# A change to a kernel

A Trainium2 kernel in Tile. Each change is traced through the code before it is run; then its result is given, and at the end why.

## The inputs

From the reference program:

~~~python
kernel_name = 'mk_conv_preact_d2_conv_nchw512_8a238e'
~~~

The reference program's inputs, by name, type and shape:

~~~text
x: float32 [8, 512, 32, 32]
L0_conv_cv1_w: float32 [512, 512, 1, 1]
L0_conv_cv1_bn: float32 [4, 512]
L0_conv_cv2_w: float32 [512, 1024, 1, 1]
L0_conv_cv2_bn: float32 [4, 512]
L0_conv_m_cv1_w: float32 [2, 256, 256, 3, 3]
L0_conv_m_cv1_bn: float32 [2, 4, 256]
L0_conv_m_qkv_w: float32 [2, 768, 256, 1, 1]
L0_conv_m_rw: float32 [2, 1, 4, 64, 1, 32]
L0_conv_m_rh: float32 [2, 1, 4, 64, 32, 1]
L0_conv_m_cv2_w: float32 [2, 256, 256, 1, 1]
L0_conv_m_cv2_bn: float32 [2, 4, 256]
L1_conv_conv: float32 [512, 512, 1, 1]
L1_conv_S: float32 [512, 16]
L1_conv_T: float32 [512, 16]
~~~

## The kernel

This version passes the check below.

~~~python
from contextlib import ExitStack
import concourse.bass as bass
import concourse.tile as tile
from concourse import mybir
from concourse.bass import ts
from concourse.masks import make_identity
from concourse._compat import with_exitstack
F32 = mybir.dt.float32
AF = mybir.ActivationFunctionType
ALU = mybir.AluOpType
AX = mybir.AxisListType
PSUM = bass.MemoryType.PSUM
IN_ORDER = mybir.DependencyInfo(mybir.DependencyClass.NoSync, mybir.DependencyReason.DATA)
P = 128
NB = 8
CT = 4
IT = 2
F = 32
HW = F * F
HALF = 512
NBLK = 2
HD = 64
NG = 16
KT = 8
NGR = 17
BN_CV1, BN_CV2, BN_M1, BN_M2, BN_ALL = 0, 4, 8, 12, 16
@with_exitstack
def conv_preact_kernel(ctx: ExitStack, tc: tile.TileContext, x, cv1, cv2, mcv1, qkv, mcv2, bn, rw, rh, conv, s_in, t_in, out):
    nc = tc.nc
    stt = nc.vector.scalar_tensor_tensor
    def pool(name, bufs, **kw):
        return ctx.enter_context(tc.tile_pool(name=name, bufs=bufs, **kw))
    const = pool("const", 1)
    dram = pool("dram", 1, space=bass.MemoryType.DRAM)
    small = pool("small", 2)
    qp = pool("qp", 2)
    kp_ = pool("kvp", 3)
    stp = pool("stp", 10)
    one = pool("one", 1)
    wp = pool("wp", 4)
    gx = pool("gx", 4)
    wm = pool("wm", 1)
    gy = pool("gy", 4)
    gr = pool("gr", 2)
    tp = pool("tp", 3)
    wt = pool("wt", 3)
    ps_m = pool("ps_m", 1, space=PSUM)
    ps_o = pool("ps_o", 1, space=PSUM)
    ps_f = pool("ps_f", 5, space=PSUM)
    def pair(p, tag, name):
        return p.tile([P, 2, HALF], F32, tag=tag, name=name)
    def bank(name):
        return ps_f.tile([P, HALF], F32, tag="bank", name=name)
    def half_tile(name):
        return tp.tile([P, HALF], F32, tag="t", name=name)
    def flat(t):
        return t.rearrange("p a b -> p (a b)")
    def load(dst, src):
        nc.sync.dma_start(out=dst, in_=src)
    def weights(name, shape, src):
        t = wp.tile([P, *shape], F32, tag="w", name=name)
        load(t, src)
        return t
    bn_sb = const.tile([P, 4, BN_ALL], F32, name="bn_sb")
    s_sb = const.tile([P, 2, CT, NG], F32, name="s_sb")
    rw_sb = const.tile([P, NBLK, IT, F], F32, name="rw_sb")
    rh_sb = const.tile([P, NBLK, IT, F], F32, name="rh_sb")
    w_m1 = [[dram.tile([P, IT, IT, 3, P], F32, name=f"w_m1_{i}_{r}") for r in range(6)] for i in range(NBLK)]
    w_l1 = [dram.tile([P, CT, 256], F32, name=f"w_l1_{c}") for c in range(2)]
    r_dram = [dram.tile([P, IT, HW], F32, name=f"r_{i}") for i in range(NBLK)]
    y_dram = [[dram.tile([P, IT, HW], F32, name=f"y_{n}_{j}") for j in range(4)] for n in range(NB)]
    x2_dram = [dram.tile([P, 2, CT, HALF], F32, name=f"x2_{n}") for n in range(NB)]
    ident = const.tile([P, P], F32, name="ident")
    make_identity(nc, ident)
    ones = const.tile([P, P], F32, name="ones")
    nc.gpsimd.memset(ones, 1.0)
    mhalf = const.tile([P, BN_ALL], F32, name="mhalf")
    nc.gpsimd.memset(mhalf, -0.5)
    gmat = const.tile([P, P], F32, name="gmat")
    nc.gpsimd.memset(gmat, 1.0 / 16.0)
    g3 = gmat.rearrange("p (g e) -> p g e", e=16)
    nc.gpsimd.affine_select(out=g3, in_=g3, pattern=[[-16, 8], [0, 16]], compare_op=ALU.is_ge, fill=0.0, base=0, channel_multiplier=1)
    nc.gpsimd.affine_select(out=g3, in_=g3, pattern=[[16, 8], [0, 16]], compare_op=ALU.is_ge, fill=0.0, base=15, channel_multiplier=-1)
    ybuf = const.tile([P, IT, F + 4, F], F32, name="ybuf")
    nc.vector.memset(ybuf, 0.0)
    planes = [const.tile([P, NGR, F + 2], F32, name=f"plane{j}") for j in range(4)]
    for t in planes:
        nc.gpsimd.memset(t, 0.0)
    plane_count = [0]
    def y_rows(c, h):
        return ybuf[:, c, 1 + 16 * h : 17 + 16 * h].rearrange("p r x -> p (r x)")
    bn_s = const.tile([P, BN_ALL], F32, name="bn_s")
    bn_b = const.tile([P, BN_ALL], F32, name="bn_b")
    def bn_silu(dst, src, col):
        nc.scalar.activation(dst, src, AF.Silu, bias=bn_b[:, col : col + 1], scale=bn_s[:, col : col + 1])
    class GroupNorm:
        def __init__(self, name):
            self.name = name
            self.st = small.tile([P, CT, 2, 6], F32, tag="st", bufs=3, name=f"st_{name}")
        def stats(self, k, h, src):
            nc.vector.bn_stats(self.st[:, k, h], src)
        def mean(self):
            self.mv = small.tile([P, CT, 2], F32, tag="mv", name=f"mv_{self.name}")
            for k in range(CT):
                nc.vector.bn_aggr(self.mv[:, k], self.st[:, k].rearrange("p h s -> p (h s)"))
            ps = bank(f"gm_{self.name}")
            nc.tensor.matmul(ps[:, :CT], gmat, self.mv[:, :, 0], start=True, stop=True)
            self.gm = small.tile([P, CT], F32, tag="gm", name=f"gms_{self.name}")
            nc.vector.tensor_copy(self.gm, ps[:, :CT])
            self.d = small.tile([P, CT], F32, tag="gd", name=f"gd_{self.name}")
            nc.vector.tensor_tensor(self.d, self.mv[:, :, 0], self.gm, ALU.subtract)
            nc.vector.tensor_tensor(self.d, self.d, self.d, ALU.mult)
            nc.vector.tensor_tensor(self.d, self.d, self.mv[:, :, 1], ALU.add)
        def var(self):
            ps = bank(f"gv_{self.name}")
            nc.tensor.matmul(ps[:, :CT], gmat, self.d, start=True, stop=True)
            v = small.tile([P, CT], F32, tag="gv", name=f"gvs_{self.name}")
            nc.vector.tensor_scalar_add(v, ps[:, :CT], 1e-5)
            self.rstd = small.tile([P, CT], F32, tag="gr", bufs=3, name=f"gr_{self.name}")
            nc.gpsimd.tensor_tensor(self.rstd, v, mhalf[:, :CT], ALU.pow)
            self.off = small.tile([P, CT], F32, tag="go", bufs=3, name=f"go_{self.name}")
            stt(self.off, self.gm, -1.0, self.rstd, ALU.mult, ALU.mult)
        def apply(self, k, dst, src):
            nc.scalar.activation(dst, src, AF.Identity, bias=self.off[:, k : k + 1], scale=self.rstd[:, k : k + 1])
    class Whole(float):
        pass
    def accumulate(ps, terms):
        for n, (w, moving) in enumerate(terms):
            nc.tensor.matmul(ps, w, moving, start=(n == 0), stop=(n == len(terms) - 1))
            if n % 2 and n < len(terms) - 1:
                yield 1.72
        return Whole(1.72)
    turn = []
    def in_turn(instruction):
        if turn:
            tc.add_manual_dep(instruction.ins, turn.pop().ins.name, IN_ORDER, reason="order of VectorE")
        turn.append(instruction)
    def act_turn(instruction):
        if act_last:
            tc.add_manual_dep(instruction.ins, act_last.pop().ins.name, IN_ORDER, reason="order of ScalarE")
        act_last.append(instruction)
    act_last = []
    def pe_turn(instruction):
        if pe_last:
            tc.add_manual_dep(instruction.ins, pe_last.pop().ins.name, IN_ORDER, reason="order of TensorE")
        pe_last.append(instruction)
    pe_last = []
    class Spread:
        def __init__(self, ops, delay, gap):
            self.ops, self.done = ops, 0
            for n in range(len(ops)):
                clock.at(delay + gap * n, lambda n=n: self.upto(n + 1))
        def upto(self, n):
            while self.done < n:
                self.done += 1
                in_turn(self.ops[self.done - 1]())
    class Image:
        def __init__(self, n):
            self.n = n
        def load_x(self, h):
            tiles = []
            for kp in range(2):
                t = pair(gx, "gx", f"x_{self.n}_{h}_{kp}")
                load(t, x[self.n, kp, :, :, ts(h, HALF)])
                tiles.append(t)
            return tiles
        def measure_x(self):
            self.gn0 = GroupNorm(f"a{self.n}")
            for h in range(2):
                for kp, t in enumerate(self.load_x(h)):
                    for k in range(2):
                        self.gn0.stats(2 * kp + k, h, t[:, k])
        def norm_x(self, tiles, k=None):
            for k in range(CT) if k is None else (k,):
                t = tiles[k // 2][:, k % 2]
                self.gn0.apply(k, t, t)
        def conv1(self, h, tiles, order=(1, 0)):
            n = self.n
            for cp in order:
                w = weights(f"w_cv1_{n}_{h}_{cp}", (CT, 256), cv1[cp])
                for co in range(IT):
                    ps = bank(f"cv1_{n}_{cp}_{co}_{h}")
                    us = yield from accumulate(ps, [(w[:, k, ts(co, P)], tiles[k // 2][:, k % 2]) for k in range(CT)])
                    t = half_tile(f"y0_{n}_{cp}_{co}_{h}")
                    bn_silu(t, ps, BN_CV1 + IT * cp + co)
                    load(y_dram[n][cp][:, co, ts(h, HALF)], t)
                    yield us
        def load_y(self):
            assert self.halves == 2
            for c in range(IT):
                load(ybuf[:, c, 1 : F + 1].rearrange("p r x -> p (r x)"), y_dram[self.n][1][:, c])
        def transform(self, i, delay, gap):
            name = f"{self.n}_{i}"
            groups = ybuf.rearrange("p c r x -> p (c r x)").rearrange("p (g r x) -> p g r x", r=4, x=F)
            d = self.d = [groups[:, 0:NGR, r] for r in range(4)] + [groups[:, 1 : NGR + 1, r] for r in range(2)]
            tt = nc.vector.tensor_tensor
            t = self.t = {}
            def temp(nm):
                t[nm] = wt.tile([P, NGR, F], F32, tag="wt", name=f"{nm}_{name}")
                return t[nm]
            def plane(r):
                plane_count[0] += 1
                t[r] = planes[plane_count[0] % 4]
                return t[r][:, :, 1 : F + 1]
            self.inputs = Spread(
                [
                    lambda: stt(temp("a"), d[2], -4.0, d[4], ALU.mult, ALU.add),
                    lambda: stt(temp("b"), d[1], -4.0, d[3], ALU.mult, ALU.add),
                    lambda: tt(plane(1), t["a"], t["b"], ALU.add),
                    lambda: tt(plane(2), t["a"], t["b"], ALU.subtract),
                    lambda: tt(temp("a2"), d[4], d[2], ALU.subtract),
                    lambda: tt(temp("b2"), d[3], d[1], ALU.subtract),
                    lambda: stt(plane(3), t["b2"], 2.0, t["a2"], ALU.mult, ALU.add),
                    lambda: stt(plane(4), t["b2"], -2.0, t["a2"], ALU.mult, ALU.add),
                ],
                delay,
                gap,
            )
        def conv3(self, i):
            n = self.n
            name = f"{n}_{i}"
            self.inputs.upto(3)
            t, d = self.t, self.d
            def plane():
                plane_count[0] += 1
                return planes[plane_count[0] % 4]
            def inner(u):
                return u[:, :, 1 : F + 1]
            def product(r, u):
                w = weights(f"w_m1_{name}_{r}", (IT, IT, 3, P), w_m1[i][r])
                ps = bank(f"m1_{name}_{r}")
                terms = [(c, dx) for c in range(IT) for dx in range(3)]
                for co in range(IT):
                    for j, (c, dx) in enumerate(terms):
                        nc.tensor.matmul(
                            ps[:, ts(co, 256)].rearrange("p (t x) -> p t x", x=F),
                            w[:, co, c, dx],
                            u[:, 9 * c : 9 * c + 8, dx : dx + F],
                            start=(j == 0),
                            stop=(j == len(terms) - 1),
                        )
                        if j % 3 == 2 and (co, j) != (1, 5):
                            yield 1.33
                self.ps = ps
            z = self.z = qp.tile([P, IT, HW], F32, tag="z", bufs=1, name=f"z_{name}")
            y4 = z.rearrange("p c (t j x) -> p (c t) j x", j=4, x=F)
            y = [y4[:, :, j] for j in range(4)]
            def tx(ap):
                return ap.rearrange("p (g x) -> p g x", x=F)
            mm, ss, dd = (pair(wm, q, f"{q}_{name}") for q in ("mm", "ss", "dd"))
            yield from product(1, t[1])
            nc.scalar.copy(mm[:, 0], self.ps)
            yield 1.33
            self.inputs.upto(4)
            yield from product(2, t[2])
            self.inputs.upto(8)
            a, b = t["a2"], t["b2"]
            nc.vector.tensor_tensor(ss[:, 0], mm[:, 0], self.ps, ALU.add)
            nc.vector.tensor_tensor(dd[:, 0], mm[:, 0], self.ps, ALU.subtract)
            u0, u5 = plane(), plane()
            nc.gpsimd.tensor_tensor(inner(u0), d[0], d[2], ALU.subtract)
            nc.gpsimd.tensor_tensor(inner(u5), d[5], d[3], ALU.subtract)
            in_turn(stt(inner(u0), inner(u0), 4.0, a, ALU.mult, ALU.add))
            in_turn(stt(inner(u5), b, -4.0, inner(u5), ALU.mult, ALU.add))
            yield 1.33
            yield from product(3, t[3])
            nc.scalar.copy(mm[:, 1], self.ps)
            yield 1.33
            yield from product(4, t[4])
            nc.vector.tensor_tensor(ss[:, 1], mm[:, 1], self.ps, ALU.add)
            nc.vector.tensor_tensor(dd[:, 1], mm[:, 1], self.ps, ALU.subtract)
            sums = Spread(
                [
                    lambda: stt(y[2], tx(ss[:, 1]), 4.0, tx(ss[:, 0]), ALU.mult, ALU.add),
                    lambda: nc.vector.tensor_tensor(ss[:, 0], ss[:, 0], ss[:, 1], ALU.add),
                    lambda: stt(y[1], tx(dd[:, 1]), 2.0, tx(dd[:, 0]), ALU.mult, ALU.add),
                    lambda: stt(dd[:, 0], dd[:, 1], 8.0, dd[:, 0], ALU.mult, ALU.add),
                ],
                1.0,
                1.3,
            )
            yield 1.33
            yield from product(0, u0)
            sums.upto(2)
            nc.vector.tensor_tensor(y[0], tx(self.ps), tx(ss[:, 0]), ALU.add)
            yield 1.33
            yield from product(5, u5)
            sums.upto(4)
            nc.vector.tensor_tensor(y[3], tx(self.ps), tx(dd[:, 0]), ALU.add)
            for co in range(IT):
                bn_silu(z[:, co], z[:, co], BN_M1 + IT * i + co)
            yield 1.33
        def project(self, i):
            name = f"{self.n}_{i}"
            z = self.z
            self.q = qp.tile([P, IT, HW], F32, tag="q", name=f"q_{name}")
            self.k, self.v = [], []
            w = weights(f"w_qkv_{name}", (IT, 768), qkv[i])
            for hp in range(IT):
                k = kp_.tile([P, HW], F32, tag="k", name=f"k_{name}_{hp}")
                v = kp_.tile([P, KT, P], F32, tag="v", name=f"v_{name}_{hp}")
                self.k.append(k)
                self.v.append(v)
                load(k, r_dram[i][:, hp])
                for sel in (1, 0):
                    for h in range(2):
                        ps = bank(f"qk_{name}_{hp}_{sel}_{h}")
                        us = yield from accumulate(
                            ps, [(w[:, c, ts(IT * sel + hp, P)], z[:, c, ts(h, HALF)]) for c in range(IT)]
                        )
                        if sel == 0:
                            nc.scalar.mul(self.q[:, hp, ts(h, HALF)], ps, HD**-0.5)
                        else:
                            dst = k[:, ts(h, HALF)]
                            nc.vector.tensor_tensor(dst, ps, dst, ALU.add)
                        yield us
                for j4 in range(2):
                    ps = bank(f"v_{name}_{hp}_{j4}")
                    for j in range(4):
                        for c in range(IT):
                            nc.tensor.matmul(
                                ps[:, ts(j, P)],
                                z[:, c, ts(4 * j4 + j, P)],
                                w[:, c, 512 + P * hp : 512 + P * hp + P],
                                start=(c == 0),
                                stop=(c == IT - 1),
                            )
                    nc.scalar.copy(v[:, 4 * j4 : 4 * j4 + 4].rearrange("p j c -> p (j c)"), ps)
                    yield 0.89
        def conv_m2(self, i):
            n = self.n
            name = f"{n}_{i}"
            w = weights(f"w_m2_{name}", (IT, 256), mcv2[i])
            q = self.q
            for h in range(2):
                res = pair(gr, "gr", f"res_{name}_{h}")
                load(res, y_dram[n][1 + i][:, :, ts(h, HALF)])
                for co in range(IT):
                    ps = bank(f"m2_{name}_{co}_{h}")
                    us = yield from accumulate(ps, [(w[:, c, ts(co, P)], q[:, c, ts(h, HALF)]) for c in range(IT)])
                    t = half_tile(f"m2s_{name}_{co}_{h}")
                    bn_silu(t, ps, BN_M2 + IT * i + co)
                    dst = y_rows(co, h) if i == 0 else res[:, co]
                    nc.vector.tensor_tensor(dst, res[:, co], t, ALU.add)
                    load(y_dram[n][2 + i][:, co, ts(h, HALF)], dst)
                    yield us
        def load_ys(self, h):
            tiles = []
            for j in range(4):
                t = pair(gy, "gy", f"y_{self.n}_{h}_{j}")
                load(t, y_dram[self.n][j][:, :, ts(h, HALF)])
                tiles.append(t)
            return tiles
        def conv2(self, h, ys):
            n = self.n
            if h == 0:
                self.gn1 = GroupNorm(f"b{n}")
            for cp in range(2):
                res = pair(gr, "gr", f"xr_{n}_{h}_{cp}")
                load(res, x[n, cp, :, :, ts(h, HALF)])
                for c in range(2):
                    co = 2 * cp + c
                    w = weights(f"w_cv2_{n}_{h}_{co}", (2 * CT, P), cv2[co])
                    ps = bank(f"cv2_{n}_{h}_{co}")
                    us = yield from accumulate(ps, [(w[:, k], ys[k // 2][:, k % 2]) for k in range(2 * CT)])
                    t = half_tile(f"cv2s_{n}_{h}_{co}")
                    bn_silu(t, ps, BN_CV2 + co)
                    nc.vector.tensor_tensor(res[:, c], res[:, c], t, ALU.add)
                    self.gn1.stats(co, h, res[:, c])
                    if c == 0:
                        yield us
                load(x2_dram[n][:, h, 2 * cp : 2 * cp + 2], res)
                yield us
        def load_x2(self, h):
            tiles = []
            for kp in range(2):
                t = pair(gy, "gy", f"x2_{self.n}_{h}_{kp}")
                load(t, x2_dram[self.n][:, h, 2 * kp : 2 * kp + 2])
                tiles.append(t)
            return tiles
        def norm_x2(self, tiles, k):
            t = tiles[k // 2][:, k % 2]
            self.gn1.apply(k, t, t)
        def last(self, h, xn):
            n = self.n
            for cp in range(2):
                res = pair(gr, "gr", f"x2r_{n}_{h}_{cp}")
                load(res, x2_dram[n][:, h, 2 * cp : 2 * cp + 2])
                w = weights(f"w_l1_{n}_{h}_{cp}", (CT, 256), w_l1[cp])
                for c in range(2):
                    ps = bank(f"l1_{n}_{h}_{2 * cp + c}")
                    us = yield from accumulate(ps, [(w[:, k, ts(c, P)], xn[k // 2][:, k % 2]) for k in range(CT)])
                    nc.vector.tensor_tensor(res[:, c], ps, res[:, c], ALU.add)
                    if c == 0:
                        yield us
                load(out[n, cp, :, :, ts(h, HALF)], res)
                yield us
    class Unit:
        def __init__(self, im, i, hp, half):
            self.name = f"{im.n}_{i}_{hp}_{half}"
            self.im, self.hp, self.half = im, hp, half
            self.st, self.mx = [], None
        def begin(self):
            self.q, self.k, self.v = self.im.q, self.im.k[self.hp], self.im.v[self.hp]
        def logits(self, t):
            if t == 0:
                self.begin()
            lg = [bank(f"lg_{self.name}_{t}_{h}") for h in range(2)]
            for h in range(2):
                r = slice(HD * h, HD * h + HD)
                pe_turn(
                    nc.tensor.matmul(
                        lg[h], self.k[r, ts(t, P)], self.q[r, self.hp, ts(self.half, HALF)], start=True, stop=True
                    )
                )
            st = pair(stp, "st", f"st_{self.name}_{t}")
            self.st.append(st)
            for h in range(2):
                act_turn(nc.scalar.copy(st[:, h], lg[h]))
            if t == 1:
                self.mx = pair(one, "mx", f"mx_{self.name}")
            for h in range(2 if t else 0):
                so_far = self.st[0] if t == 1 else self.mx
                in_turn(nc.vector.tensor_tensor(self.mx[:, h], so_far[:, h], lg[h], ALU.max))
        def top(self):
            self.nm = small.tile([P, 2, 4], F32, tag="nm", name=f"nm_{self.name}")
            for h in range(2):
                mt = bank(f"mt_{self.name}_{h}").rearrange("p (c i) -> p c i", i=P)
                for c in range(4):
                    pe_turn(nc.tensor.transpose(mt[:, c], self.mx[:, h, ts(c, P)], ident))
                nc.vector.tensor_reduce(self.nm[:, h], mt, AX.X, ALU.max, negate=True)
        def spread(self):
            self.mb = pair(ps_m, "mb", f"mb_{self.name}")
            for h in range(2):
                for c in range(4):
                    pe_turn(
                        nc.tensor.transpose(self.mb[:, h, ts(c, P)], self.nm[:, h, c : c + 1].to_broadcast([P, P]), ident)
                    )
        def soften(self, t):
            st = flat(self.st[t])
            in_turn(nc.vector.tensor_tensor(st, st, flat(self.mb), ALU.add))
        def exponent(self, t):
            st = flat(self.st[t])
            act_turn(nc.scalar.activation(st, st, AF.Exp))
            if t == 1:
                self.acc = pair(one, "acc", f"sum_{self.name}")
            for j in range(4 if t else 0):
                part = slice(256 * j, 256 * j + 256)
                so_far = self.st[0] if t == 1 else self.acc
                nc.gpsimd.tensor_tensor(flat(self.acc)[:, part], flat(so_far)[:, part], st[:, part], ALU.add)
        def values(self, t):
            if t == 0:
                self.po = ps_o.tile([P, HALF], F32, tag="po", name=f"po_{self.name}")
            for h in range(2):
                pe_turn(
                    nc.tensor.matmul(
                        self.po[HD * h : HD * h + HD],
                        self.v[:, t, ts(h, HD)],
                        self.st[t][:, h],
                        start=(t == 0),
                        stop=(t == KT - 1),
                    )
                )
        def finish(self):
            den = bank(f"den_{self.name}")
            for h in range(2):
                pe_turn(
                    nc.tensor.matmul(den[HD * h : HD * h + HD], ones[:, :HD], self.acc[:, h], start=True, stop=True)
                )
            self.rb = half_tile(f"rb_{self.name}")
            nc.scalar.copy(self.rb, den)
        def divide(self, part):
            r = ts(part, HALF // 2)
            nc.vector.reciprocal(self.rb[:, r], self.rb[:, r])
            q = self.q[:, self.hp, ts(self.half, HALF)]
            nc.vector.tensor_tensor(q[:, r], self.po[:, r], self.rb[:, r], ALU.mult)
    def small_parameters():
        nc.scalar.dma_start(out=s_sb[:, 0], in_=s_in)
        nc.scalar.dma_start(out=s_sb[:, 1], in_=t_in)
        nc.scalar.dma_start(out=bn_sb, in_=bn)
        nc.scalar.dma_start(out=rw_sb, in_=rw)
        nc.scalar.dma_start(out=rh_sb, in_=rh)
        nc.vector.tensor_scalar_add(bn_b, bn_sb[:, 3], 1e-3)
        nc.gpsimd.tensor_tensor(bn_s, bn_b, mhalf, ALU.pow)
        nc.vector.tensor_tensor(bn_s, bn_s, bn_sb[:, 0], ALU.mult)
        nc.vector.tensor_tensor(bn_b, bn_sb[:, 2], bn_s, ALU.mult)
        nc.vector.tensor_tensor(bn_b, bn_sb[:, 1], bn_b, ALU.subtract)
    def positions(i):
        for hp in range(IT):
            t = pair(stp, "st", f"r_{i}_{hp}")
            nc.gpsimd.tensor_tensor(
                flat(t).rearrange("p (r c) -> p r c", c=F),
                rw_sb[:, i, hp].unsqueeze(1).to_broadcast([P, F, F]),
                rh_sb[:, i, hp].unsqueeze(2).to_broadcast([P, F, F]),
                ALU.add,
            )
            load(r_dram[i][:, hp], flat(t))
    def transform_weights(i):
        for co in range(IT):
            def piece(nm):
                return flat(pair(stp, "st", f"{nm}_{i}_{co}"))[:, : IT * 3 * P]
            w0, w1, w2 = (piece(f"raw{dy}") for dy in range(3))
            for dy, t in enumerate((w0, w1, w2)):
                load(t, mcv1[i, co, dy])
            a, e, g1, c, f, g3 = (piece(nm) for nm in ("ga", "ge", "g1", "gc", "gf", "g3"))
            nc.scalar.mul(a, w1, 1.0 / 6.0)
            nc.gpsimd.tensor_tensor(e, w0, w2, ALU.add)
            stt(g1, e, -1.0 / 6.0, a, ALU.mult, ALU.subtract)
            stt(e, e, -1.0 / 6.0, a, ALU.mult, ALU.add)
            nc.scalar.mul(a, w0, 0.25)
            nc.scalar.mul(c, w1, 1.0 / 12.0)
            stt(f, w0, 0.25, w2, ALU.mult, ALU.add)
            stt(g3, f, 1.0 / 6.0, c, ALU.mult, ALU.add)
            stt(f, f, 1.0 / 6.0, c, ALU.mult, ALU.subtract)
            for r, t in enumerate((a, g1, e, g3, f, w2)):
                load(w_m1[i][r][:, co].rearrange("p c t o -> p (c t o)"), t)
    table_results = []
    def tables():
        scr = flat(pair(gr, "gr", "scr")).rearrange("p (a k g) -> p a k g", a=8, g=NG)
        gi = scr[:, 0]
        gi_i = scr[:, 7].bitcast(mybir.dt.int32)
        nc.gpsimd.iota(gi_i, pattern=[[0, 2 * CT], [1, NG]], base=-NG, channel_multiplier=0)
        nc.vector.tensor_copy(gi, gi_i)
        full = [P, 2 * CT, NG]
        sc = s_sb.rearrange("p a k g -> p (a k) g")
        cols = small.tile([P, 4, 2 * CT], F32, tag="cols", bufs=1, name="cols")
        top, rsum, gain, idx = (cols[:, j] for j in range(4))
        def wide(v):
            return v.unsqueeze(2).to_broadcast(full)
        e, oh, lower = scr[:, 1], scr[:, 2], scr[:, 3]
        nc.vector.tensor_reduce(top, sc, AX.X, ALU.max)
        nc.vector.tensor_tensor(e, sc, wide(top), ALU.subtract)
        nc.scalar.activation(e, e, AF.Exp)
        nc.vector.tensor_reduce(rsum, e, AX.X, ALU.add)
        nc.vector.reciprocal(rsum, rsum)
        nc.vector.tensor_tensor(e, e, wide(rsum), ALU.mult)
        nc.vector.tensor_reduce(gain, e, AX.X, ALU.max)
        nc.vector.tensor_tensor(oh, e, wide(gain), ALU.is_equal)
        nc.vector.tensor_tensor(oh, oh, gi, ALU.mult)
        nc.vector.tensor_reduce(idx, oh, AX.X, ALU.min)
        nc.vector.tensor_tensor(oh, gi, wide(idx), ALU.is_equal)
        nc.vector.tensor_tensor(lower, gi, wide(idx), ALU.is_gt)
        pre = scr[:, 4]
        nc.vector.tensor_reduce(pre[:, 0], lower[:, CT:].rearrange("p c g -> p g c"), AX.X, ALU.add)
        for k in range(1, CT):
            nc.vector.tensor_tensor(pre[:, k], pre[:, k - 1], oh[:, CT + k - 1], ALU.add)
        yield
        oht = pair(gr, "gr", "oht")[:NG]
        for a in range(2):
            ps = bank(f"oht_{a}")
            for k in range(CT):
                nc.tensor.transpose(ps[:NG, ts(k, P)], oh[:, CT * a + k], ident)
            nc.vector.tensor_copy(oht[:, a], ps[:NG])
        tri = small.tile([P, P], F32, tag="tri", bufs=1, name="tri")
        nc.gpsimd.affine_select(
            out=tri, in_=ones, pattern=[[1, P]], compare_op=ALU.is_gt, fill=0.0, base=0, channel_multiplier=-1
        )
        rank = small.tile([P, CT], F32, tag="rank", bufs=1, name="rank")
        ps = bank("rank").rearrange("p (k g) -> p k g", g=NG)[:, :CT]
        nc.tensor.matmul(ps, ones, pre[:, :CT], start=True, stop=False)
        nc.tensor.matmul(ps, tri, oh[:, CT:], start=False, stop=True)
        nc.vector.tensor_tensor(e[:, :CT], ps, oh[:, CT:], ALU.mult)
        nc.vector.tensor_reduce(rank, e[:, :CT], AX.X, ALU.add)
        table_results.extend((gain, oht, rank))
        yield
    def last_weights(gain, oht, rank):
        weff = [pair(stp, "st", f"weff_{j}") for j in range(2)]
        for j in range(2):
            load(weff[j], conv[:, 2 * j : 2 * j + 2])
        yield
        for k in range(CT):
            ps = bank(f"mask_{k}")
            nc.tensor.matmul(ps, oht[:, 1, ts(k, P)], oht[:, 0], start=True, stop=True)
            wk = weff[k // 2][:, k % 2]
            stt(wk, wk, gain[:, CT + k : CT + k + 1], ps, ALU.mult, ALU.mult)
        yield
        io = pair(stp, "st", "io")
        io_i = io[:, 1].bitcast(mybir.dt.int32)
        nc.gpsimd.iota(io_i, pattern=[[1, HALF]], base=0, channel_multiplier=0)
        nc.vector.tensor_copy(io[:, 0], io_i)
        perm = [pair(stp, "st", f"perm_{j}") for j in range(2)]
        for k in range(CT):
            nc.vector.tensor_scalar(perm[k // 2][:, k % 2], io[:, 0], rank[:, k : k + 1], None, ALU.is_equal)
        yield
        w1 = [pair(stp, "st", f"w1_{j}") for j in range(2)]
        for o in range(CT):
            ps = bank(f"w1_{o}")
            for k in range(CT):
                nc.tensor.matmul(
                    ps, perm[k // 2][:, k % 2, ts(o, P)], weff[k // 2][:, k % 2], start=(k == 0), stop=(k == CT - 1)
                )
            nc.vector.tensor_copy(w1[o // 2][:, o % 2], ps)
            if o % 2:
                yield
        for i in range(CT):
            ps = bank(f"w2_{i}")
            for k in range(CT):
                nc.tensor.matmul(
                    ps, w1[k // 2][:, k % 2, ts(i, P)], perm[k // 2][:, k % 2], start=(k == 0), stop=(k == CT - 1)
                )
            t = half_tile(f"wl_{i}")
            nc.vector.tensor_scalar(t, ps, gain[:, i : i + 1], None, ALU.mult)
            for c in range(2):
                load(w_l1[c][:, i], t[:, ts(c, 256)])
    images = [Image(n) for n in range(NB)]
    slots = []
    for p in range(0, NB, 2):
        slots += [(images[p], 0), (images[p + 1], 0), (images[p], 1), (images[p + 1], 1)]
    units = [Unit(im, i, hp, half) for im, i in slots for hp in range(IT) for half in range(2)]
    class Clock:
        def __init__(self):
            self.now, self.due = 0.0, []
        def at(self, delay, f):
            self.due.append((self.now + delay, f))
        def tick(self, us):
            self.now += us
            while self.due and min(d for d, _ in self.due) <= self.now:
                j = min(range(len(self.due)), key=lambda j: self.due[j][0])
                self.due.pop(j)[1]()
        def run(self, g):
            for us in g:
                self.tick(us)
        def flush(self):
            for _, f in sorted(self.due, key=lambda d: d[0]):
                f()
            self.due.clear()
    clock = Clock()
    class Item:
        def __init__(self):
            self.ready = 0.0
            self.tiles = None
            self.past = set()
        def blocked(self):
            return False
        def early(self):
            pass
        def setup(self):
            pass
    class First(Item):
        def __init__(self, im, h):
            super().__init__()
            self.im, self.h = im, h
        def early(self):
            if self.h == 0:
                self.im.measure_x()
                clock.at(12.0, self.im.gn0.mean)
                clock.at(16.0, self.im.gn0.var)
                self.im.normed = clock.now + 16.0
        def setup(self):
            self.tiles = self.im.load_x(self.h)
            wait = max(5.0, self.im.normed + 0.5 - clock.now)
            for k in range(CT):
                clock.at(wait + 2.0 * k, lambda k=k: self.im.norm_x(self.tiles, k))
            self.ready = clock.now + wait + 8.0
        def body(self):
            yield from self.im.conv1(self.h, self.tiles)
            self.im.halves = self.h + 1
    class Second(Item):
        def __init__(self, im, h):
            super().__init__()
            self.im, self.h = im, h
        def setup(self):
            self.tiles = self.im.load_ys(self.h)
            self.ready = clock.now + 6.0
        def body(self):
            yield from self.im.conv2(self.h, self.tiles)
            if self.h == 1:
                mean, var = (11.0, 16.0) if self.im.n < NB - 1 else (5.0, 8.0)
                clock.at(mean, self.im.gn1.mean)
                clock.at(var, self.im.gn1.var)
                self.im.normed = clock.now + var
                self.im.measured = True
                bg.prepare()
    class Last(Item):
        def __init__(self, im, h):
            super().__init__()
            self.im, self.h = im, h
        def blocked(self):
            return not hasattr(self.im, "measured")
        def setup(self):
            self.tiles = self.im.load_x2(self.h)
            wait = max(5.0, self.im.normed + 0.5 - clock.now)
            for k in range(CT):
                clock.at(wait + 2.0 * k, lambda k=k: self.im.norm_x2(self.tiles, k))
            self.ready = clock.now + wait + 8.0
        def body(self):
            return self.im.last(self.h, self.tiles)
    class Background:
        def __init__(self):
            self.items, self.cur, self.prepared, self.begun = [], None, 0, 0
            self.first = 0
            self.over = 0.0
        def add(self, *items):
            self.items += items
        def prepare(self):
            for j, stage in ((self.first + 1, "early"), (self.first, "early"), (self.first, "setup")):
                if j < len(self.items):
                    it = self.items[j]
                    if stage not in it.past and not (stage == "setup" and it.blocked()):
                        it.past.add(stage)
                        getattr(it, stage)()
        def take(self, us, force=False, wait=False):
            us, self.over = us - self.over, 0.0
            done, cost = 0.0, Whole()
            while done < us or not isinstance(cost, Whole):
                if self.cur is None:
                    self.prepare()
                    if self.first == len(self.items):
                        return
                    it = self.items[self.first]
                    if "setup" not in it.past or (clock.now < it.ready and not force):
                        if not wait:
                            return
                        done += 0.5
                        yield Whole(0.5)
                        continue
                    if clock.now < it.ready:
                        clock.flush()
                    self.first += 1
                    self.cur = (it, it.body())
                    self.prepare()
                it, g = self.cur
                cost = next(g, None)
                if cost is None:
                    self.cur, cost = None, Whole()
                    continue
                done += cost
                yield cost
            self.over = done - us
    bg = Background()
    def call(f, *a):
        f(*a)
        return
        yield
    def finishing(im):
        bg.add(Second(im, 0), Second(im, 1), held.pop(), Last(im, 0))
        held.append(Last(im, 1))
        bg.prepare()
    def slot_filler(s):
        prev = slots[s - 1] if s else (None, 0)
        nxt = slots[s + 1] if s + 1 < len(slots) else (None, 0)
        todo, needed = [], 0.0
        def add(us, g):
            nonlocal needed
            todo.append((us, g))
            needed += us
        im, i = nxt
        add(8.0, bg.take(8.0))
        if im and i == 1:
            add(7.0, im.conv_m2(0))
            add(0.0, call(im.transform, 1, 2.0, 3.3))
            add(9.0, bg.take(9.0))
        products = im.conv3(i) if im else iter(())
        if prev[1] == 1:
            if im:
                add(21.3, (us for _, us in zip(range(16), products)))
            add(7.0, prev[0].conv_m2(1))
            add(0.0, call(lambda: finishing(prev[0])))
        if im:
            add(10.7 if prev[1] == 1 else 32.0, products)
            add(7.0, bg.take(7.0))
        if im:
            add(21.0, im.project(i))
        if s + 2 < len(slots) and slots[s + 2][1] == 0:
            add(0.0, call(slots[s + 2][0].load_y))
            add(0.0, call(slots[s + 2][0].transform, 0, 8.0, 3.3))
        rest = SHARE - needed if im else 70.0
        if rest > 0:
            todo.append((rest, bg.take(rest, wait=True)))
        total = sum(c for c, _ in todo)
        return needed, total, todo
    SHARE = 103.0
    small_parameters()
    def start(im, pool_, tag):
        n = im.n
        im.gn0 = GroupNorm(f"a{n}")
        tiles = {}
        for h in range(2):
            for kp in range(2):
                t = tiles[h, kp] = pair(pool_, tag, f"x_{n}_{h}_{kp}")
                load(t, x[n, kp, :, :, ts(h, HALF)])
                for k in range(2):
                    im.gn0.stats(2 * kp + k, h, t[:, k])
        return tiles
    def start_norm(im, tiles):
        for h in range(2):
            im.norm_x([tiles[h, kp] for kp in range(2)])
    def start_conv(im, tiles, w):
        n = im.n
        for cp in (1, 0):
            for h in range(2):
                for co in range(IT):
                    ps = bank(f"cv1_{n}_{cp}_{co}_{h}")
                    terms = [(w[cp][:, k, ts(co, P)], tiles[h, k // 2][:, k % 2]) for k in range(CT)]
                    us = yield from accumulate(ps, terms)
                    t = half_tile(f"y0_{n}_{cp}_{co}_{h}")
                    bn_silu(t, ps, BN_CV1 + IT * cp + co)
                    load(y_dram[n][cp][:, co, ts(h, HALF)], t)
                    yield us
        im.halves = 2
    first, second = images[:2]
    tiles = start(first, gx, "gx")
    w = [weights(f"w_cv1_{cp}", (CT, 256), cv1[cp]) for cp in (1, 0)][::-1]
    first.gn0.mean()
    first.gn0.var()
    start_norm(first, tiles)
    tiles2 = start(second, gy, "gy")
    clock.at(5.0, second.gn0.mean)
    clock.at(9.0, second.gn0.var)
    clock.at(11.0, lambda: start_norm(second, tiles2))
    clock.at(12.0, lambda: transform_weights(0))
    ranks = tables()
    clock.at(14.0, lambda: next(ranks))
    clock.at(26.0, lambda: next(ranks))
    clock.run(start_conv(first, tiles, w))
    first.load_y()
    bg.add(*(First(m, h) for m in images[2:] for h in range(2)))
    held = [bg.items.pop()]
    clock.run(start_conv(second, tiles2, w))
    positions(0)
    bg.prepare()
    first.transform(0, 0.0, 0.0)
    side = last_weights(*table_results)
    for n, us in enumerate(first.conv3(0)):
        clock.tick(us)
        if n % 3 == 0:
            next(side, None)
    for _ in side:
        pass
    transform_weights(1)
    positions(1)
    clock.run(bg.take(7.0, force=True))
    clock.run(first.project(0))
    second.load_y()
    second.transform(0, 8.0, 1.3)
    for t in range(0, KT, 2):
        units[0].logits(t)
        units[0].logits(t + 1)
        clock.run(bg.take(6.8))
    before = None
    for s in range(len(slots)):
        needed, total, todo = slot_filler(s)
        state = {"done": 0.0}
        def filler():
            for us, g in todo:
                start = state["done"]
                for cost in g:
                    clock.tick(cost)
                    state["done"] += cost
                    yield
                state["done"] = max(state["done"], start + us)
        fill = filler()
        def advance(share):
            goal = max(share * total, min(1.0, share / 0.74) * needed + 0.1)
            while state["done"] < goal:
                if next(fill, "end") == "end":
                    break
        steps = 4 * (KT + 2)
        for j in range(4):
            u = units[4 * s + j]
            nxt = units[4 * s + j + 1] if 4 * s + j + 1 < len(units) else None
            base = j * (KT + 2)
            advance((base + 0.7) / steps)
            u.top()
            clock.tick(0.9)
            advance((base + 1.4) / steps)
            u.spread()
            clock.tick(0.9)
            advance((base + 2) / steps)
            for t in range(0, KT, 2):
                if before and t == 0:
                    before.finish()
                    clock.tick(0.9)
                u.soften(t)
                u.soften(t + 1)
                if t:
                    u.exponent(t)
                lag = u if t else before
                if lag:
                    lag.values((t - 2) % KT)
                    lag.values((t - 1) % KT)
                    clock.tick(2.0)
                if before and t == 0:
                    before.divide(0)
                    before.divide(1)
                if nxt:
                    nxt.logits(t)
                    nxt.logits(t + 1)
                    clock.tick(2.0)
                if not t:
                    u.exponent(t)
                u.exponent(t + 1)
                advance((base + 4 + t) / steps)
            before = u
        for _ in fill:
            pass
    before.finish()
    before.values(KT - 2)
    before.values(KT - 1)
    before.divide(0)
    before.divide(1)
    im = images[NB - 1]
    clock.run(bg.take(7.0, force=True))
    clock.run(im.conv_m2(1))
    finishing(im)
    bg.add(*held)
    clock.run(bg.take(1e3, force=True))
def kernel(**inputs):
    import numpy as np
    import concourse.bacc as bacc
    from concourse.bass_utils import run_bass_kernel_spmd
    a = {k: np.asarray(v) for k, v in inputs.items()}
    def tiled(w):
        w = w.reshape(*w.shape[:-2], -1, P, w.shape[-1])
        return np.swapaxes(w, -3, -2)
    def bn_cols(p):
        return p.reshape(4, -1, P).transpose(2, 0, 1)
    def halves(w):
        return w.reshape(P, -1, 2, 256).transpose(2, 0, 1, 3)
    m1, m2 = a["L0_conv_m_cv1_bn"], a["L0_conv_m_cv2_bn"]
    bns = [a["L0_conv_cv1_bn"], a["L0_conv_cv2_bn"], *m1, *m2]
    taps = a["L0_conv_m_cv1_w"].reshape(NBLK, IT, P, IT, P, 3, 3).transpose(0, 1, 5, 4, 3, 6, 2)
    arrays = {
        "x": a["x"].reshape(NB, 2, 2, P, HW).transpose(0, 1, 3, 2, 4),
        "cv1": halves(tiled(a["L0_conv_cv1_w"][:, :, 0, 0].T)),
        "cv2": a["L0_conv_cv2_w"][:, :, 0, 0].reshape(CT, P, 2 * CT, P).transpose(0, 3, 2, 1),
        "mcv1": taps.reshape(NBLK, IT, 3, P, IT * 3 * P),
        "qkv": tiled(a["L0_conv_m_qkv_w"][:, :, :, 0, 0].transpose(0, 2, 1)),
        "mcv2": tiled(a["L0_conv_m_cv2_w"][:, :, :, 0, 0].transpose(0, 2, 1)),
        "bn": np.concatenate([bn_cols(p) for p in bns], axis=2),
        "rw": a["L0_conv_m_rw"].reshape(NBLK, IT, P, F).transpose(2, 0, 1, 3),
        "rh": a["L0_conv_m_rh"].reshape(NBLK, IT, P, F).transpose(2, 0, 1, 3),
        "conv": tiled(a["L1_conv_conv"][:, :, 0, 0]),
        "s": tiled(a["L1_conv_S"]),
        "t": tiled(a["L1_conv_T"]),
    }
    nc = bacc.Bacc("TRN2", target_bir_lowering=False, num_devices=1)
    given, args = {}, []
    for name, v in arrays.items():
        v = np.ascontiguousarray(v)
        given[f"in_{name}"] = v
        args.append(nc.dram_tensor(f"in_{name}", v.shape, mybir.dt.from_np(v.dtype), kind="ExternalInput").ap())
    args.append(nc.dram_tensor("out_0", (NB, 2, P, 2, HW), F32, kind="ExternalOutput").ap())
    with tile.TileContext(nc) as tc:
        conv_preact_kernel(tc, *args)
    r = run_bass_kernel_spmd(nc, [given], core_ids=[0])
    return r.results[0]["out_0"].transpose(0, 1, 3, 2, 4).reshape(NB, 512, F, F)
~~~

## The check

Each version is built for the chip and then run in the instruction-level simulator with its race detector on. The run must end, and the outputs must be finite and agree with the reference within bounds. A version can fail by a data race, a semaphore race, a deadlock, NaN or inf, wrong values, a read of memory that it has not written, or a refusal by the build. The simulator fills memory that was never written with NaN and refuses most reads of bytes that still belong to an earlier tile. Tile gives a tile its slot at its first write; tiles of one tag take their slots in the order in which the code first writes them, while other ready work may be reordered; a deadlock over slots is found when the kernel is built.

## Change 1, to the kernel above

~~~diff
--- before.py
+++ after.py
@@ -121,7 +121,9 @@
             self.off = small.tile([P, CT], F32, tag="go", bufs=3, name=f"go_{self.name}")
             stt(self.off, self.gm, -1.0, self.rstd, ALU.mult, ALU.mult)
         def apply(self, k, dst, src):
-            nc.scalar.activation(dst, src, AF.Identity, bias=self.off[:, k : k + 1], scale=self.rstd[:, k : k + 1])
+            return nc.scalar.activation(
+                dst, src, AF.Identity, bias=self.off[:, k : k + 1], scale=self.rstd[:, k : k + 1]
+            )
     class Whole(float):
         pass
     def accumulate(ps, terms):
@@ -154,6 +156,18 @@
             while self.done < n:
                 self.done += 1
                 in_turn(self.ops[self.done - 1]())
+    class Later:
+        def __init__(self, delay):
+            self.delay, self.waiting = delay, []
+        def add(self, f):
+            self.waiting.append(f)
+            clock.at(self.delay, lambda: self.upto(f))
+        def upto(self, f):
+            while f in self.waiting:
+                self.waiting.pop(0)()
+        def flush(self):
+            if self.waiting:
+                self.upto(self.waiting[-1])
     class Image:
         def __init__(self, n):
             self.n = n
@@ -171,9 +185,11 @@
                     for k in range(2):
                         self.gn0.stats(2 * kp + k, h, t[:, k])
         def norm_x(self, tiles, k=None):
-            for k in range(CT) if k is None else (k,):
-                t = tiles[k // 2][:, k % 2]
-                self.gn0.apply(k, t, t)
+            for j in range(CT) if k is None else (k,):
+                t = tiles[j // 2][:, j % 2]
+                a = self.gn0.apply(j, t, t)
+                if k is not None:
+                    act_turn(a)
         def conv1(self, h, tiles, order=(1, 0)):
             n = self.n
             for cp in order:
@@ -332,6 +348,7 @@
             name = f"{n}_{i}"
             w = weights(f"w_m2_{name}", (IT, 256), mcv2[i])
             q = self.q
+            later = Later(2.0)
             for h in range(2):
                 res = pair(gr, "gr", f"res_{name}_{h}")
                 load(res, y_dram[n][1 + i][:, :, ts(h, HALF)])
@@ -341,8 +358,12 @@
                     t = half_tile(f"m2s_{name}_{co}_{h}")
                     bn_silu(t, ps, BN_M2 + IT * i + co)
                     dst = y_rows(co, h) if i == 0 else res[:, co]
-                    nc.vector.tensor_tensor(dst, res[:, co], t, ALU.add)
-                    load(y_dram[n][2 + i][:, co, ts(h, HALF)], dst)
+                    def add(h=h, co=co, dst=dst, src=res[:, co], t=t):
+                        in_turn(nc.vector.tensor_tensor(dst, src, t, ALU.add))
+                        load(y_dram[n][2 + i][:, co, ts(h, HALF)], dst)
+                    later.add(add)
+                    if (h, co) == (1, IT - 1):
+                        later.flush()
                     yield us
         def load_ys(self, h):
             tiles = []
@@ -355,6 +376,7 @@
             n = self.n
             if h == 0:
                 self.gn1 = GroupNorm(f"b{n}")
+            later = Later(3.0)
             for cp in range(2):
                 res = pair(gr, "gr", f"xr_{n}_{h}_{cp}")
                 load(res, x[n, cp, :, :, ts(h, HALF)])
@@ -365,12 +387,15 @@
                     us = yield from accumulate(ps, [(w[:, k], ys[k // 2][:, k % 2]) for k in range(2 * CT)])
                     t = half_tile(f"cv2s_{n}_{h}_{co}")
                     bn_silu(t, ps, BN_CV2 + co)
-                    nc.vector.tensor_tensor(res[:, c], res[:, c], t, ALU.add)
-                    self.gn1.stats(co, h, res[:, c])
-                    if c == 0:
-                        yield us
-                load(x2_dram[n][:, h, 2 * cp : 2 * cp + 2], res)
-                yield us
+                    def add(cp=cp, c=c, co=co, res=res, t=t):
+                        in_turn(nc.vector.tensor_tensor(res[:, c], res[:, c], t, ALU.add))
+                        self.gn1.stats(co, h, res[:, c])
+                        if c == 1:
+                            load(x2_dram[n][:, h, 2 * cp : 2 * cp + 2], res)
+                    later.add(add)
+                    if (cp, c) == (1, 1):
+                        later.flush()
+                    yield us
         def load_x2(self, h):
             tiles = []
             for kp in range(2):
@@ -380,7 +405,7 @@
             return tiles
         def norm_x2(self, tiles, k):
             t = tiles[k // 2][:, k % 2]
-            self.gn1.apply(k, t, t)
+            act_turn(self.gn1.apply(k, t, t))
         def last(self, h, xn):
             n = self.n
             for cp in range(2):
@@ -444,6 +469,10 @@
             act_turn(nc.scalar.activation(st, st, AF.Exp))
             if t == 1:
                 self.acc = pair(one, "acc", f"sum_{self.name}")
+            if t and self is units[-1]:
+                so_far = self.st[0] if t == 1 else self.acc
+                in_turn(nc.vector.tensor_tensor(flat(self.acc), flat(so_far), st, ALU.add))
+                return
             for j in range(4 if t else 0):
                 part = slice(256 * j, 256 * j + 256)
                 so_far = self.st[0] if t == 1 else self.acc
~~~

### Trace

1. The hunks in order.
 - `apply` now returns its ScalarE activation.
 - A class `Later` holds closures, fired by `clock.at` or flushed.
 - `norm_x` with a given `k` puts the activation in `act_turn`. It touches `gx` tiles (4 slots).
 - `conv_m2` defers add and store by 2.0 and puts the add in `in_turn`. It touches `gr` (2 slots), `t` (3 slots), `ybuf` and `y_dram`.
 - `conv2` defers add, stats and store by 3.0. It touches `gr`, `t`, `gn1.st` and `x2_dram`.
 - `norm_x2` puts the activation in `act_turn`. It touches `gy` tiles (4 slots).
 - `exponent` for `units[-1]` accumulates `acc` on VectorE in one instruction, in `in_turn`.

2. `Later`: can a closure run twice or never? `upto(f)` pops only `while f in self.waiting`, so a clock entry left after a flush does nothing. Order stays first in, first out. Both users flush after the last `later.add`. The closures bind `h, co, dst, src, t` or `cp, c, co, res, t` by default arguments; the `h` of `conv2` is a fixed parameter.

3. `conv_m2`: are consumers emitted before the deferred writes? The last bank is (h, co) = (1, 1). It adds, flushes, then yields. `im.transform(1, ...)` is a later `todo` entry, so the `ybuf` writes precede it. `finishing` follows `conv_m2(1)` likewise, so the `y_dram` stores come before `load_ys`. Those orders survive.

4. `t` slots: can the deferral need a fourth? Each `conv_m2` bank ticks 1.72. Tile 0 is due at 2.0, so it is still pending after its own tick, and fires at 3.44, after tile 1 was written. After any tick one is pending; `rb` from `finish` makes two. A middle mix, `conv2` suspended with one pending and the first `conv_m2` tile, plus `rb`, is at most three. Three slots hold it.

5. `gr` slots: `conv2` may be suspended after (cp 1, c 0) with `xr_..._1` live while `conv_m2` takes `res_0` and `res_1`. `res_1` gets the slot of `res_0`, whose final add is now emitted after the load of `res_1`. Does the add wait on `res_1`? Its `in_turn` predecessors are emitted earlier and touch only `res_0` or other tags, so it can go first. No cycle there.

6. `conv2` stats: the last add of h = 1 is flushed inside the body, and `gn1.mean` is put on the clock only after `yield from self.im.conv2(...)` returns. All of `st` is written before `bn_aggr`.

7. The `exponent` branch: at t = 1 `acc` = `st[0]` + `st[1]`, later `acc` + `st[t]`. All operands are fp32 SBUF of 128 partitions and 1024 elements, legal for VectorE, and `st[0]` was exponentiated before. `finish` reads `acc` afterwards. Values are the same sum.

8. `norm_x` in the ScalarE chain: can the norm depend on something emitted later? For `First`, item j holds 2 `gx` tiles, and the setup of j+1 takes 2 more, after `measure_x` tiles rotate through the two free ones, released by `bn_stats` outside the chain. The norms of j+1 therefore do not need the body of j to end. This chain entry can proceed.

9. `norm_x2` in the ScalarE chain: same question for `gy`. `finishing` gives the order `bg.add(Second(im, 0), Second(im, 1), held.pop(), Last(im, 0))`. At the first call `held` is a `First`. From the second call, for image 1, it is `Last(images[0], 1)`, directly behind `Second(images[1], 1)`.
 `take` does `self.first += 1`, makes the body, and calls `self.prepare()` before any matmul of that body. So when `Second(im1, 1)` starts, `Last(im0, 1).setup()` runs. `blocked()` is false, since `images[0].measured` was set earlier in the queue.

10. Which slots does that setup need? `load_ys(1)` of image 1 holds 4 `gy` tiles, all of `gy = pool("gy", 4)`. `load_x2` writes two more. `terms` of `conv2` are `ys[k // 2][:, k % 2] for k in range(2 * CT)` for every `co`, so each of the four tiles is read again at co = 3. None is released before the co = 3 matmuls. The load of `x2_0_1_0` thus waits for matmuls emitted later in the code.

11. When are the norms emitted? `normed` of image 0 is long past, so `wait` = 5.0 and the norms come at 5, 7, 9 and 11 on the clock. The `conv2` body costs 4 × 4 × 1.72 = 27.5, with co = 3 starting near 20.6 of its own cost, and attention ticks add to the clock besides. All four norms are emitted, hence chained, before the co = 3 bank.

12. What is emitted between the norms and co = 3? `advance` moves the filler by a few microseconds per pair of `t`, and each pair emits `nxt.logits(t)` and `nxt.logits(t + 1)`: four `bank` tiles. About 10 to 15 microseconds of filler remain, spread over several pairs, so eight or more `lg` banks come first, against 5 `bank` slots.
 Each `lg` bank is read by `act_turn(nc.scalar.copy(st[:, h], lg[h]))`. These copies are now behind the norm by `add_manual_dep` on ScalarE.

13. Following the cycle: the norm of `x2_0_1_0` needs its load; the load needs a `gy` slot; that slot needs the co = 3 matmuls of `cv2_1_1_3`; these need a `bank` slot, given in code order after the `lg` banks; those banks, more than five, are released only after their `scalar.copy`; the copies wait for the norm. Can the scheduler slip past? The co = 3 matmuls cannot take a bank ahead of earlier `lg` tiles of the same tag, and the chain forbids a copy ahead of the norm. Before the change, the norm was outside the chain and could be postponed freely.

14. Could the whole `conv2` body be emitted without attention between? The takes are 8.0, 9.0, 7.0 and a rest, all run by `advance` with goals a few microseconds apart, so a body of 27.5 always spans several. The same pattern repeats for later images.

15. Weighing: the deferred adds, the slot counts of `t` and `gr` and the last unit's sum hold up. The new `act_turn` in `norm_x2` closes a cycle of slots and ScalarE order that no schedule avoids. The forecast is a deadlock over slots, found when the kernel is built, before any value is computed.

Verdict before the run: it deadlocks (chance of passing: 10 in 100).

### Result

The version deadlocked.

~~~text
DeadlockException: Deadlock detected!
Tile k_3_1_1_8084 (needed by I-8086, InstDMACopy from kernel.py::59) is waiting for a slot of tag 'k' of pool 'kvp' (bufs=3); all of that tag's slots are held by k_2_1_0_6967, k_2_1_1_7077, k_3_1_0_8010.
Tile x2_0_1_0_7296 (needed by I-7297, InstDMACopy from kernel.py::59) is waiting for a slot of tag 'gy' of pool 'gy' (bufs=4); all of that tag's slots are held by y_1_1_0_6373, y_1_1_1_6375, y_1_1_2_6377, y_1_1_3_6379.
Tile res_3_0_0_7451 (needed by I-7452, InstDMACopy from kernel.py::59) is waiting for a slot of tag 'gr' of pool 'gr' (bufs=2); all of that tag's slots are held by xr_1_1_0_7300, xr_1_1_1_7368.
Tile w_m1_3_1_2_7673 (needed by I-7674, InstDMACopy from kernel.py::59) is waiting for a slot of tag 'w' of pool 'wp' (bufs=4); all of that tag's slots are held by w_cv2_1_1_3_7518, w_l1_0_1_0_7579, w_m1_3_1_1_7628, w_m2_3_0_7449.
If the tiles on a line above must be live at the same time, raise bufs= for their tag or give some of them another tag.
  line 973, in kernel: with tile.TileContext(nc) as tc:
~~~

## Trying a fix

Steps 9 to 13 found this fault: `x2_0_1_0` waits for a `gy` slot held by `y_1_1_0` to `y_1_1_3`, whose last reads follow `lg` copies chained behind its norm. Only `h` = 1 of `Last` follows a `Second`, so only its norms must leave the chain.

~~~diff
--- before.py
+++ after.py
@@ -404,7 +404,9 @@
                 tiles.append(t)
             return tiles
-        def norm_x2(self, tiles, k):
+        def norm_x2(self, tiles, k, h):
             t = tiles[k // 2][:, k % 2]
-            act_turn(self.gn1.apply(k, t, t))
+            a = self.gn1.apply(k, t, t)
+            if h == 0:
+                act_turn(a)
         def last(self, h, xn):
             n = self.n
@@ -711,5 +713,5 @@
             wait = max(5.0, self.im.normed + 0.5 - clock.now)
             for k in range(CT):
-                clock.at(wait + 2.0 * k, lambda k=k: self.im.norm_x2(self.tiles, k))
+                clock.at(wait + 2.0 * k, lambda k=k: self.im.norm_x2(self.tiles, k, self.h))
             self.ready = clock.now + wait + 8.0
         def body(self):
~~~

The `h` = 1 norms can again be postponed while attention copies free banks for co = 3. The `h` = 0 norms stay chained: their item follows a `First` or a `Last`, so the four `y` tiles already have all their readers emitted. The remaining risk is a second cycle through the deferred adds, the three `t` slots or the two `gr` slots, which this deadlock could have hidden. The counts in steps 4 and 5 make that the less likely outcome. Chance of passing: 84 in 100.

The patched version passed the check.

The run confirms that taking the `h` = 1 norms out of the ScalarE chain removes the deadlock, and that the kept hunks pass together; none was tested alone, and the patched version was not run on a chip. It cures the fault for the check. It gives up the fixed place of those norms, also for `Last(images[7], 1)`, which follows a `Last` and did not need it. No other printed place needs mending.

## Why change 1 failed

The deciding rule joins Tile's order of first writes within a tag, which is stated, with the edges of `add_manual_dep`, which are in the code. A member of a manual chain must not wait for a slot whose release needs a later member.

Before the change the same early `load_x2` existed, but the norm stood outside the chain, so later copies and Exps could pass it. The bank link is only likely, since the message prints no line for tag `bank`.

On a chip. The build stops while the instructions are being ordered, so no program exists and nothing reaches a chip.

The trace in hindsight. Steps 9 to 11 and 13 decided it; the message confirms the tiles of step 10.

Step 4 is false where it says "After any tick one is pending": a tick of attention between two banks can fire the pending add, and the flush leaves none. Its bound of three stands.

Step 5 is false where it says that the earlier members of the VectorE chain touch "only `res_0` or other tags". The add of `conv2` on `xr_..._1` is in that chain and its tile has the tag `gr`. That tile gets its slot before `res_0`, so the add does not wait on `res_1`, and the step's result stands.

Step 14 is false where it says "a body of 27.5 always spans several". For `images[7]` the body runs in one `clock.run(bg.take(1e3, force=True))`, with no attention between. So "The same pattern repeats for later images" fails for that one.

Step 12's "eight or more `lg` banks" and "About 10 to 15 microseconds" are estimates, not counts. Step 13's bank link is not shown by the message and remains likely.

The patched version keeps the deferred adds, the VectorE sum of the last unit, and the chained norms of `norm_x` and of `Last` with `h` = 0. Its pass agrees with the trace's finding that the deferred adds, the sum and the norms of `norm_x` hold up. The trace did not judge the norms of `Last` with `h` = 0 on their own.

To carry over. When an instruction is added to a manual order chain, check whether its input tile is prefetched into a pool whose slots are freed only by work emitted later, and whether that work needs a later member of the chain. If so, break the cycle: take that instruction out of the chain, place it in the chain after the members that the work needs, or give its tile a slot that does not depend on that work. An instruction for which the answer is no does not close such a cycle through its input tile.
